# A change to a kernel

A Trainium2 kernel in raw Bass. Each change is traced through the code before it is run; then its result is given, and at the end why.

## The inputs

From the reference program:

~~~python
kernel_name = 'mk_macaron_d2_jaxref_r8_332c07'
~~~

The reference program's inputs, by name, type and shape:

~~~text
L0_attn_x: float32 [4, 1024, 128]
L0_attn_w_qkv: float32 [3072, 128]
L0_attn_w_out: float32 [128, 1024]
L0_attn_b_out: float32 [128]
L0_ffn_ln1_weight: float32 [128]
L0_ffn_ln1_bias: float32 [128]
L0_ffn_ln2_weight: float32 [128]
L0_ffn_ln2_bias: float32 [128]
L0_ffn_qkv_weight: float32 [192, 128]
L0_ffn_proj_weight: float32 [128, 128]
L0_ffn_router_weight: float32 [8, 128]
L0_ffn_moe_w1: float32 [8, 128, 256]
L0_ffn_moe_w2: float32 [8, 256, 128]
L1_attn_A: float32 [32, 32]
L1_attn_Bm: float32 [32, 128]
L1_attn_C: float32 [128, 32]
L1_attn_D: float32 [128, 128]
L1_attn_ln_w: float32 [128]
L1_attn_ln_b: float32 [128]
L1_attn_W1: float32 [512, 128]
L1_attn_b1: float32 [512]
L1_attn_W2: float32 [128, 512]
L1_attn_b2: float32 [128]
L1_ffn_w1: float32 [512, 128]
L1_ffn_b1: float32 [512]
L1_ffn_w2: float32 [128, 512]
L1_ffn_b2: float32 [128]
~~~

## The kernel

This version passes the check below. Parts that the changes do not touch are left out, as marked.

~~~python
import concourse.bass as bass
from concourse import mybir
from contextlib import ExitStack
F32 = mybir.dt.float32
F16 = mybir.dt.float16
U32 = mybir.dt.uint32
ALU = mybir.AluOpType
ACT = mybir.ActivationFunctionType
AX = mybir.AxisListType
NB, SEQ, D = 4, 1024, 128
GROUPS = SEQ // 128
EPS = 1e-5
MASKED = -1e30
ONE = 1
# ... lines 15 to 21 left out
FC = 4
STATE = 32
def causal_moe_ffn(nc, S, tag, s_weights, weights_loaded):
# ... lines 25 to 28 left out
    with ExitStack() as ctx:
# ... lines 30 to 34 left out
        def sem(name):
            sems.append(ctx.enter_context(nc.semaphore(f"{tag}_{name}")))
# ... lines 37 to 50 left out
        after = sb("after", [128, NB, D])
# ... lines 52 to 73 left out
        def grp(t, g):
            return t[:, bass.ds(g, 1), :, :].rearrange("p a s d -> p (a s) d")
        with nc.Block() as block:
            @block.sync
            def _(sp):
# ... lines 79 to 81 left out
            def _(pool):
# ... lines 83 to 123 left out
            def _(act):
# ... lines 125 to 182 left out
            def _(pe):
# ... lines 184 to 187 left out
                def p_turn1(g):
# ... lines 189 to 191 left out
                def p_qkv(g):
# ... lines 193 to 197 left out
                def p_turn2(g):
# ... lines 199 to 201 left out
                def p_proj(g):
# ... lines 203 to 207 left out
                def p_turn3(g):
                    pe.wait_ge(s_xn2, ONE + g + 1)
                    turn_tiles(xn2, s_turn3)
                def p_router(g, b):
# ... lines 212 to 263 left out
            def _(dve):
# ... lines 265 to 349 left out
                def v_weights(g, b):
                    dve.wait_ge(s_gexp, ONE + g + 1)
                    dve.tensor_reduce(gsmall[:, 1, :], gate[:, :, :], AX.X, ALU.add)
                    dve.drain()
                    dve.reciprocal(gsmall[:, 2, :], gsmall[:, 1, :])
                    dve.drain()
                    dve.scalar_tensor_tensor(gate[:, :, :], gate[:, :, :], 0.5,
                                             gsmall[:, 2, :].unsqueeze(2).broadcast_to([128, NB, EXPERTS]),
                                             ALU.mult, ALU.mult)
                    dve.drain()
                    for s in range(NB):
                        dve.max(top[:, s, :], gate[:, s, :])
                    dve.drain()
                    for s in range(NB):
                        dve.max_index(topi[:, s, :], top[:, s, :], gate[:, s, :])
                    dve.drain()
                    dve.tensor_copy(topf[:, :, :], topi[:, :, :])
                    dve.drain()
                    ids = expert_ids[:, :].unsqueeze(1).unsqueeze(1).broadcast_to([128, NB, TOP_K, EXPERTS])
                    best = lambda t: t[:, :, 0:TOP_K].unsqueeze(3).broadcast_to([128, NB, TOP_K, EXPERTS])
                    dve.tensor_tensor(pick[:, :, :, :], ids, best(topf), ALU.is_equal)
                    dve.drain()
                    dve.tensor_tensor(pick[:, :, :, :], pick[:, :, :, :], best(top), ALU.mult)
                    dve.drain()
                    dve.tensor_tensor(weight[b][:, :, :], pick[:, :, 0, :], pick[:, :, 1, :], ALU.add)
                    dve.drain()
                def add_expert(g, b, e):
                    dve.wait_ge(s_down, ONE + EXPERTS * g + e + 1)
                    dve.wait_ge(s_add, ONE + EXPERTS * g + e)
                    xg = grp(x, g)
                    for s in range(NB):
                        last = dve.scalar_tensor_tensor(xg[:, s, :], down[e % 2][:, s * 128:(s + 1) * 128],
                                                        weight[b][:, s, e:e + 1], xg[:, s, :],
                                                        ALU.mult, ALU.add)
                    last.then_inc(s_add, 1)
                def residual(g):
                    xg = grp(x, g)
                    dve.scalar_tensor_tensor(xg, after[:, :, :], 0.5, xg, ALU.mult, ALU.add)
                    dve.drain()
                def between(g, b, e, front, back):
                    if e == 0 and back:
                        v_values(g + 1)
                    if e == 1 and back:
                        v_heads(g + 1)
                    if e == 2 and front:
                        v_norm1(g + 2, b)
                    if e == 3 and back:
                        v_after(g + 1, 1 - b)
                    if e == 4 and back:
                        v_norm2(g + 1)
                        residual(g + 1)
                    if e == 5 and front:
                        v_scores(g + 2)
                    if e == 6 and front:
                        v_shift(g + 2)
                    if e == 6 and back:
                        v_logits(g + 1)
                    if e == 7 and back:
                        v_weights(g + 1, 1 - b)
                def group(g, b, front, back):
                    if front:
                        v_stats(g + 2)
                    for e in range(EXPERTS):
                        add_expert(g, b, e)
                        between(g, b, e, front, back)
# ... lines 415 to 451 left out
def routed_ffn_and_recurrence(nc, S, out, s_store):
# ... lines 453 to 458 left out
    with ExitStack() as ctx:
# ... lines 460 to 480 left out
        after = sb("after", [128, NB, D])
# ... lines 482 to 489 left out
        NORMS, FFNS = ("a", "p", "r", "z"), ("a", "r", "z")
# ... lines 491 to 498 left out
        mixed, resid = sb("mixed", [128, NB, D]), sb("resid", [128, NB, D])
        hidden = {k: [sb(f"h_{k}{c}", [128, 512]) for c in range(FC)] for k in FFNS}
        sgn = sb("sgn", [128, 2, FC, 128])
        alpha = sb("alpha", [128, FC + 1])
        scan = [bank(f"scan{i}") for i in range(2)]
# ... lines 504 to 510 stand in the diff
        s_stats, s_root = sem("stats_done"), sem("root_done")
        s_stats2, s_root2 = sem("stats2_done"), sem("root2_done")
        s_xn1, s_turn1, s_ln1T = sem("xn1_done"), sem("turned1"), sem("ln1T_done")
# ... lines 514 to 523 left out
        k_nT = {k: sem(f"nT_{k}") for k in NORMS}
# ... lines 525 to 527 left out
        k_x = {k: sem(f"x_{k}") for k in FFNS}
        s_step, s_tanh, s_out, s_zero = sem("step_product"), sem("tanh_done"), sem("mixed_product"), sem("zero_state")
        s_sign, s_bin, s_bturn, s_bready = (ctx.enter_context(nc.semaphore(n)) for n in
                                            ("m_signs", "m_binarised", "m_bin_turned", "m_bin_ready"))
        first = [sum(NB - u for u in range(t)) for t in range(NB)]
        bw1 = S["bin1"][:, :].rearrange("p (c d) -> p c d", d=D)
        bw2 = S["bin2"][:, :].rearrange("p (c h) -> p c h", h=128)
        def real(g):
            return 0 <= g < GROUPS
        def clip(g):
            return min(max(g, 0), GROUPS)
# ... lines 539 to 547 stand in the diff
                for s in sems:
                    sp.sem_inc(s, ONE)
                for g in range(GROUPS):
                    sp.wait_ge(k_x["z"], ONE + g + 1)
# ... lines 552 to 555 left out
            def _(pool):
                def power(out_, in_):
                    pool.tensor_tensor(out_, in_, minus_half[:, 0:NB], ALU.pow)
# ... lines 559 to 589 left out
                def rsqrt(k, g):
                    pool.wait_ge(k_stats[k], ONE + g + 1)
                    pool.wait_ge(k_xn[k], ONE + g)
                    pool.tensor_tensor(kroot[k][:, 0, :], kmv[k][:, :, 1], epsilon[:, 0:NB], ALU.add)
                    pool.drain()
                    pool.tensor_tensor(kroot[k][:, 1, :], kroot[k][:, 0, :], minus_half[:, 0:NB],
                                       ALU.pow).then_inc(k_root[k], 1)
                def routed(m, g):
                    if real(m + 2):
                        a1(m + 2)
                    if real(g - 1):
                        rsqrt("r", g - 1)
# ... lines 602 to 609 left out
                rsqrt("a", 0)
                a1(3)
                a2(2)
# ... lines 613 to 626 stand in the diff
                    for s in range(NB):
                        dve.bn_stats(stats[:, s, :], grp(g)[:, s, :])
                    dve.drain()
# ... lines 630 to 632 left out
                def v_norm1(g):
                    dve.wait_ge(s_root, ONE + g + 1)
                    dve.wait_ge(s_turn1, ONE + g)
                    for s in range(NB):
                        dve.tensor_scalar(hs[g % 2][:, s, :], grp(g)[:, s, :], mv[:, s, 0:1], roots[:, 1, s:s + 1],
                                          ALU.subtract, ALU.mult)
                    for s in range(NB):
                        last = dve.tensor_scalar(xn1[:, s, :], grp(g)[:, s, :], mv[:, s, 0:1], roots[:, 4, s:s + 1],
# ... lines 641 to 708 left out
                def v_weights(g):
# ... lines 710 to 734 left out
                def add_expert(g, e):
                    dve.wait_ge(s_down, ONE + EXPERTS * g + e + 1)
                    dve.wait_ge(s_add, ONE + EXPERTS * g + e)
                    for s in range(NB):
                        last = dve.scalar_tensor_tensor(grp(g)[:, s, :], down[:, s * 128:(s + 1) * 128],
                                                        weight[g % 2][:, s, e:e + 1], grp(g)[:, s, :],
                                                        ALU.mult, ALU.add)
                    last.then_inc(s_add, 1)
                def residual(g):
                    dve.scalar_tensor_tensor(grp(g), after[:, :, :], 0.5, grp(g), ALU.mult, ALU.add)
                    dve.drain()
                def k_statistics(k, g, src):
                    for s in range(NB):
                        dve.bn_stats(kstats[k][:, s, :], src[:, s, :])
                    dve.drain()
                    for s in range(NB):
                        last = dve.bn_aggr(kmv[k][:, s, :], kstats[k][:, s, :])
                    last.then_inc(k_stats[k], 1)
                def k_norm(k, g, src):
                    dve.wait_ge(k_root[k], ONE + g + 1)
                    dve.wait_ge(k_turn[k], ONE + g)
                    for s in range(NB):
                        last = dve.tensor_scalar(xn[k][g % 2][:, s, :], src[:, s, :], kmv[k][:, s, 0:1],
                                                 kroot[k][:, 1, s:s + 1], ALU.subtract, ALU.mult)
                    last.then_inc(k_xn[k], 1)
                def v_nT(k, g):
                    dve.wait_ge(k_turn[k], ONE + g + 1)
                    src = misc(k, g)
                    if k == "p":
                        dve.tensor_copy(nT[k][g % 2][:, :].rearrange("p (t s) -> p s t", s=NB),
                                        src[:, :].rearrange("p (s t) -> p s t", s=NB)).then_inc(k_nT[k], 1)
                        return
                    dve.wait_ge(k_up[k], ONE + FC * g)
                    if k == "r":
                        dve.tensor_scalar(nT[k][0][:, :], src[:, :], S["lnw_rnn"], S["lnb_rnn"],
                                          ALU.mult, ALU.add).then_inc(k_nT[k], 1)
                    else:
                        dve.tensor_copy(nT[k][0][:, :], src[:, :]).then_inc(k_nT[k], 1)
                def v_update_bin(k, g):
                    dve.wait_ge(k_down[k], ONE + g + 1)
                    dve.scalar_tensor_tensor(resid[:, :, :], misc(k, g)[:, :].rearrange("p (s d) -> p s d", d=D), 0.5,
                                             rows[:, 3, :].unsqueeze(1).broadcast_to([128, NB, D]), ALU.mult, ALU.add)
                    dve.drain()
                    dve.tensor_tensor(grp(g), grp(g), resid[:, :, :], ALU.add).then_inc(k_x[k], 1)
                    dve.drain()
                def v_mix(g):
                    dve.wait_ge(s_out, ONE + g + 1)
                    dve.tensor_tensor(mixed[:, :, :], post_misc[:, :].rearrange("p (s d) -> p s d", d=D),
                                      xn["p"][g % 2][:, :, :], ALU.add)
                    dve.drain()
                    k_statistics("r", g, mixed)
                def v_resid(g):
                    y = xn["r"][0]
                    dve.drain()
                    dve.tensor_tensor(resid[:, :, :], y[:, :, :],
                                      rows[:, 0, :].unsqueeze(1).broadcast_to([128, NB, D]), ALU.mult)
                    dve.drain()
                    dve.tensor_tensor(resid[:, :, :], resid[:, :, :],
                                      rows[:, 1, :].unsqueeze(1).broadcast_to([128, NB, D]), ALU.add)
                    dve.drain()
                    dve.tensor_tensor(grp(g), grp(g), resid[:, :, :], ALU.add)
                    dve.drain()
                def v_update_mlp(g):
                    dve.wait_ge(k_down["r"], ONE + g + 1)
                    dve.tensor_tensor(grp(g), post_misc[:, :].rearrange("p (s d) -> p s d", d=D), grp(g),
                                      ALU.add).then_inc(k_x["r"], 1)
                    dve.drain()
                def bin_signs():
# ... lines 803 to 809 left out
                    for i, w in enumerate((bw1, bw2)):
# ... lines 811 to 815 left out
                    for i, w in enumerate((bw1, bw2)):
# ... lines 817 to 819 left out
                def bin_weights():
                    for i, (n, b) in enumerate((("bin1", post_misc), ("bin2", pre_misc))):
                        dve.wait_ge(s_bturn, i + 1)
                        dve.tensor_copy(S[n][:, :], b[:, :]).then_inc(s_bready, 1)
                def routed(m, g):
                    front, back, own, post = real(m + 2), real(m + 1), real(m), real(g - 1)
                    if front:
# ... lines 827 to 833 stand in the diff
                    if post:
                        v_mix(g - 1)
                    if (m, g) == (1, -1):
                        v_nT("a", 0)
                    if own:
                        add_expert(m, 1)
                    if back:
                        v_heads(m + 1)
                    if own:
                        add_expert(m, 2)
                    if front:
                        v_norm1(m + 2)
                    if post:
# ... lines 847 to 870 stand in the diff
                        add_expert(m, 6)
                    if (m, g) == (1, -1):
                        v_nT("p", 0)
# ... lines 874 to 904 stand in the diff
                bin_signs()
                v_norm1(0)
                bin_weights()
# ... lines 908 to 932 stand in the diff
                k_statistics("z", g - 1, grp(g - 1))
                k_norm("z", g - 1, grp(g - 1))
                v_nT("z", g - 1)
                v_update_bin("z", g - 1)
# ... lines 937 to 940 left out
            def p_turn1(pe, f):
# ... lines 942 to 944 left out
            def p_qkv(pe, f, s):
# ... lines 946 to 950 left out
            def p_turn2(pe, j):
# ... lines 952 to 955 left out
            def p_proj(pe, j):
# ... lines 957 to 961 left out
            def p_turn3(pe, j):
                pe.wait_ge(s_xn2, ONE + j + 1)
                pe.wait_ge(s_qkv, ONE + NB * clip(j + 2))
                turn_tiles(xn2, s_turn3, turn)
            def p_router(pe, j):
# ... lines 967 to 972 left out
            def up_whole(pe, m, c, g):
                pe.wait_ge(s_h, ONE + CHUNKS * m + max(c - 1, 0))
                if c < 2:
                    pe.wait_ge(k_h["a"], ONE + FC * clip(g + 1))
                    pe.wait_ge(k_h["r"], ONE + FC * clip(g - 1))
                    pe.wait_ge(k_h["z"], ONE + FC * clip(g - 2))
                nc.tensor.matmul(up[c % 2][:, :], w1[:, c * 128:(c + 1) * 128], x2T[m % 2][:, :],
                                 start=True, stop=True).then_inc(s_up, 1)
            def up_half(pe, m, c, half, g):
                if half == 0:
                    pe.wait_ge(s_h, ONE + CHUNKS * m + max(c - 1, 0))
                    if c < 2:
                        pe.wait_ge(k_h["a"], ONE + FC * clip(g + 1))
                        pe.wait_ge(k_h["r"], ONE + FC * clip(g - 1))
                        pe.wait_ge(k_h["z"], ONE + FC * clip(g - 2))
                part = slice(256 * half, 256 * half + 256)
                ins = nc.tensor.matmul(up[c % 2][:, part], w1[:, c * 128:(c + 1) * 128], x2T[m % 2][:, part],
# ... lines 990 to 992 left out
            def down_tile(pe, m, e, s):
# ... lines 994 to 1001 left out
            def k_turn_tiles(pe, k, g):
                pe.wait_ge(k_xn[k], ONE + g + 1)
                if k == "a":
                    pe.wait_ge(k_nT["p"], ONE + g)
                    if g == 0:
                        pe.wait_ge(s_bready, 2)
# ... lines 1008 to 1015 stand in the diff
                    pe.wait_ge(k_nT[k], ONE + g + 1)
                if (k, g) == ("a", 0):
                    pe.wait_ge(s_bready, 2)
# ... lines 1019 to 1021 left out
                elif before is None:
                    m = clip(g + 2 if k == "a" else GROUPS)
# ... lines 1024 to 1026 left out
                    pe.wait_ge(k_h["r"], ONE + FC * (clip(g - 2) if k == "a" else g if k == "r" else clip(g + 1)))
                    pe.wait_ge(k_h["z"], ONE + FC * (clip(g - 3) if k == "a" else clip(g - 1) if k == "r" else g))
                else:
                    pe.wait_ge(k_h[before[0]], ONE + FC * before[1] + c + 2)
            def k_up_whole(pe, k, g, c, before):
                ring_free(pe, k, g, c, before)
                nc.tensor.matmul(up_bank(k, g, c)[:, :], W1[k][:, c * 128:(c + 1) * 128], nT[k][0][:, :],
                                 start=True, stop=True).then_inc(k_up[k], 1)
            def k_up_half(pe, k, g, c, half, before):
                if half == 0:
                    ring_free(pe, k, g, c, before)
                part = slice(256 * half, 256 * half + 256)
                ins = nc.tensor.matmul(up_bank(k, g, c)[:, part], W1[k][:, c * 128:(c + 1) * 128], nT[k][0][:, part],
                                       start=True, stop=True)
                if half:
                    ins.then_inc(k_up[k], 1)
# ... lines 1043 to 1049 stand in the diff
                                           W2[k][:, c * 128:(c + 1) * 128], start=(c == 0), stop=(c == FC - 1))
                if s == NB - 1:
                    ins.then_inc(k_down[k], 1)
            def input_product(pe, g):
                pe.wait_ge(k_nT["p"], ONE + g + 1)
                pe.wait_ge(k_h["a"], ONE + FC)
                for s in range(NB):
                    part = slice(128 * s, 128 * (s + 1))
                    nc.tensor.matmul(scan[g % 2][0:STATE, part], rnnB[:, :], nT["p"][g % 2][:, part], start=(s == 0),
                                     stop=False, skip_group_check=True)
            def mix_tiles(pe, g, part):
                if part == 0:
# ... lines 1062 to 1067 stand in the diff
                    nc.tensor.matmul(dst, state[g % 2][0:STATE, :].rearrange("p (t s) -> p s t", s=NB)[:, s, :],
                                     rnnC[:, :], start=True, stop=False)
                    ins = nc.tensor.matmul(dst, nT["p"][g % 2][:, :].rearrange("p (t s) -> p s t", s=NB)[:, s, :],
# ... lines 1071 to 1096 stand in the diff
                ups = lambda e: [(up_half, (m, c, half, g)) for c in (2 * e, 2 * e + 1) for half in range(2)
                                 if real(m) and e < EXPERTS]
                order = []
                if real(m):
                    order += [(up_whole, (m, c, g)) for c in range(4)]
                    order += [(down_tile, (m, 0, s)) for s in range(NB)]
                if real(g - 2) and g - 2 != GROUPS - 2:
                    order += [(k_turn_tiles, ("z", g - 2))]
                if real(g - 1):
                    order += [(mix_tiles, (g - 1, i)) for i in range(2)]
                for e in range(EXPERTS):
                    if e:
                        order += ups(e + 1)
                    if real(m) and e:
# ... lines 1111 to 1151 stand in the diff
                def run(order):
                    for f, args in order:
                        f(pe, *args)
                def body(g):
                    b = g % 2
                    plan = slots(g)
                    for t in range(128):
                        last = state[b][:, NB * (t - 1):NB * t] if t else state[1 - b][:, 512 - NB:512]
                        pe.wait_ge(s_tanh, ONE + 128 * g + t)
                        nc.tensor.matmul(scan[b][0:STATE, NB * t:NB * (t + 1)], rnnA[:, :], last, start=False,
                                         stop=(t == 127), skip_group_check=True).then_inc(s_step, 1)
                        run([(f, args) for at, f, args in plan if at == t])
                p_turn1(pe, 0)
                for i, b in enumerate((post_misc, pre_misc)):
# ... lines 1166 to 1169 left out
                for s in range(NB):
                    p_qkv(pe, 0, s)
                run(routed_order(-1, -9))
                run(routed_order(0, -9))
                order = routed_order(1, -9)
                cut = [next(n for n, (f, args) in enumerate(order) if f is down_tile and args[1] == e) for e in (1, 3, 6)]
                run(order[:cut[0]])
                k_turn_tiles(pe, "a", 0)
                run(order[cut[0]:cut[1]])
                for c in range(FC):
                    for half in range(2):
                        k_up_half(pe, "a", 0, c, half, None)
                for s in range(NB):
                    k_down_tile(pe, "a", 0, s)
                run(order[cut[1]:cut[2]])
                k_turn_tiles(pe, "p", 0)
                run(order[cut[2]:])
                input_product(pe, 0)
                pe.wait_ge(s_zero, ONE + 1)
                for g in range(GROUPS):
                    body(g)
# ... lines 1191 to 1214 stand in the diff
                    act.wait_ge(s_turn1, ONE + f + 1)
                    act.wait_ge(s_q, ONE + NB * f)
                    nc.scalar.activation(ln1T[:, :], turn[:, :], ACT.Identity, bias=lnb1[:, :],
# ... lines 1218 to 1241 left out
                def k_gelu(k, g, c, half):
# ... lines 1243 to 1245 left out
                    part = slice(256 * half, 256 * half + 256)
                    ins = nc.scalar.activation(hidden[k][c][:, part], up_bank(k, g, c)[:, part], ACT.Gelu,
# ... lines 1248 to 1250 left out
                def plan_of(g):
                    p, plan = [], slots(g)
                    def until(at, f, *args):
                        return min([at, 127] + [t for t, f_, args_ in plan if f_ is f and args_[:len(args)] == args])
                    for at, f, args in plan:
                        if f is up_whole:
                            p.append((at, gelu, args[:2]))
                        elif f is k_up_whole:
                            p.append((at, k_gelu, args[:3] + (0,)))
                            p.append((at, k_gelu, args[:3] + (1,)))
                        elif f is up_half and args[2]:
                            m, c = args[:2]
                            p.append((until(until(at + 1, down_tile, m, c // 2), up_half, m, c + 2), gelu, (m, c)))
                        elif f is p_turn2:
                            p.append((until(at + 2, p_proj), a_headsT, args))
                        elif f is p_turn1:
                            p.append((until(at + 2, p_qkv), a_ln1T, args))
                        elif f is p_qkv:
                            p.append((until(until(at + 1, p_qkv, args[0], args[1] + 1), p_turn3), a_qkv, args))
# ... lines 1270 to 1276 stand in the diff
                    if real(g + 3):
                        p.append((127, a_gexp, (g + 3,)))
                    return p
                def body(g):
# ... lines 1281 to 1284 left out
                    for t in range(128):
                        act.wait_ge(s_step, ONE + 128 * g + t + 1)
                        nc.scalar.activation(state[b][0:STATE, NB * t:NB * (t + 1)], scan[b][0:STATE, NB * t:NB * (t + 1)],
                                             ACT.Tanh).then_inc(s_tanh, 1)
                        for at, f, args in plan:
                            if min(at, 127) == t:
                                f(*args)
                def group(m, inside):
# ... lines 1293 to 1310 stand in the diff
                    if real(m + 1):
                        a_gexp(m + 1)
                for i, w in enumerate((bw1, bw2)):
# ... lines 1314 to 1317 left out
                a_exp(0)
                group(-1, False)
                group(0, False)
# ... lines 1321 to 1327 stand in the diff
HEADS, HD, BLK, LEVELS = 16, 64, 16, 5
HH = HEADS // 2
FINE = SEQ // BLK
NBLK = [FINE // 2 ** (l + 1) for l in range(1, LEVELS + 1)]
BASE = [FINE + sum(NBLK[:l]) for l in range(LEVELS)]
QBLK = 96
assert BASE[-1] + NBLK[-1] == QBLK - 1
COLS = [SEQ // 2 ** l for l in range(LEVELS + 1)]
COL0 = [sum(COLS[:l]) for l in range(LEVELS + 1)]
# ... lines 1337 to 1341 left out
def attention_layouts(f):
# ... lines 1343 to 1347 left out
    for half in range(2):
        sel[p, half, i, head + HH * half] = 1
    selT = sel.transpose(3, 1, 2, 0).reshape(HEADS, -1)
    own = np.zeros((128, 2, HEADS), np.float32)
    for half in range(2):
        own[p, half, head + HH * half] = 1
    return {
# ... lines 1355 to 1358 left out
        "att_own": own.reshape(128, -1),
# ... lines 1360 to 1368 left out
def attention_memory(nc, ctx, A, load):
# ... lines 1370 to 1374 left out
    for i, n in enumerate(ATT_W):
# ... lines 1376 to 1378 left out
def hierarchical_attention(nc, S, att):
# ... lines 1380 to 1382 left out
    with ExitStack() as ctx:
        sb = lambda n, shape, dt=F32: ctx.enter_context(nc.sbuf_tensor("at_" + n, shape, dt))
        bank = lambda n: ctx.enter_context(nc.psum_tensor("at_" + n, [128, 512], F32))
# ... lines 1386 to 1391 left out
        xT = sb("xT", [128, sum(COLS)])
# ... lines 1393 to 1416 left out
        RING = 4
        ring = [bank(f"ring{i}") for i in range(RING)]
# ... lines 1419 to 1434 left out
        def mn_parts(k):
# ... lines 1436 to 1438 left out
            return [(b, slice(0, 512), slice(512 * j, 512 * (j + 1)), up[:, N_AT + 4:N_AT + 5])
                    for j, b in enumerate(mn_banks[k])]
# ... lines 1441 to 1461 left out
        def weight_use(u):
            c, r = divmod(u, 4)
            half, part = divmod(r, 2)
            return A_ORDER[c], half, 16 * A_ORDER[c] + 8 * part
        with nc.Block() as block:
            @block.sync
            def _(sp):
# ... lines 1469 to 1471 left out
            def _(pool):
# ... lines 1473 to 1502 left out
            def _(act):
# ... lines 1504 to 1533 left out
                def hi_xm(s, c, h):
# ... lines 1535 to 1540 left out
                    nc.scalar.activation(XH[c % 2][:, :, h, :], ring[n % RING][:, :].rearrange("p (q i) -> p q i", i=BLK),
# ... lines 1542 to 1562 left out
                def weights_out(s, u):
                    _, half, q = weight_use(u)
# ... lines 1565 to 1625 left out
            def _(pe):
# ... lines 1627 to 1645 left out
                def xm(s, c, h):
# ... lines 1647 to 1650 left out
                    pe.wait_ge(s_xlo, ONE + 48 * s + max(n - RING + 1, 0))
# ... lines 1652 to 1676 left out
                def denominators(s, coarse):
                    pe.wait_ge(s_sums, ONE + 2 * s + coarse + 1)
                    q, n = (FINE, QBLK - FINE) if coarse else (0, FINE)
                    for i in range(BLK):
                        b, at = divmod(n * i, 512)
# ... lines 1682 to 1706 left out
                def apply_weights(s, ck, half):
# ... lines 1708 to 1713 left out
                    pe.wait_ge(s_ylo, ONE + 32 * s + max(n - RING + 1, 0))
# ... lines 1715 to 1779 left out
            def _(dve):
# ... lines 1781 to 1849 left out
                def all_levels(s):
# ... lines 1851 to 1857 left out
                    for l in range(1, LEVELS + 1):
                        n, b = NBLK[l - 1], BASE[l - 1] - FINE
                        at = spots(den, l)
# ... lines 1861 to 1896 left out
                def weights_out(s, u):
                    _, half, q = weight_use(u)
# ... lines 1899 to 1990 left out
                def factors(i, k):
                    part = slice(16 * i, 16 * i + 16)
# ... lines 1993 to 2034 left out
def macaron_kernel(nc, A, out, phases):
    with ExitStack() as ctx:
# ... lines 2037 to 2063 left out
        with nc.Block() as block:
            @block.sync
            def _(sp):
                for s in range(NB):
                    sp.dma_start(S["x"][:, :, s, :], A["x"][s].rearrange("(g p) d -> p g d", p=128)).then_inc(s_first, 16)
                for loads, signal in ((first, s_first), (experts, s_experts), (others, s_others)):
                    for dst, src in loads:
                        sp.dma_start(dst[tuple(slice(None) for _ in dst.shape)], src).then_inc(signal, 16)
                sp.wait_ge(s_first, 16 * (NB + len(first)))
            @block.vector
            def _(dve):
# ... lines 2075 to 2078 left out
        for i, ph in enumerate(phases):
            if ph != "ffn" or i > 0:
                with nc.Block() as block:
                    @block.sync
                    def _(sp):
# ... lines 2084 to 2093 left out
        with nc.Block() as block:
            @block.sync
            def _(sp):
# ... lines 2097 to 2136 left out
~~~

## The check

Each version is built for the chip and then run in the instruction-level simulator with its race detector on. The run must end, and the outputs must be finite and agree with the reference within bounds. A version can fail by a data race, a semaphore race, a deadlock, NaN or inf, wrong values, a read of memory that it has not written, or a refusal by the build. The simulator fills memory that was never written with NaN and refuses most reads of bytes that still belong to an earlier tile.

## Change 1, to the kernel above

~~~diff
--- before.py
+++ after.py
@@ -504,7 +504,8 @@
         up, down, turn = [bank(f"up{i}") for i in range(2)], bank("down"), bank("turn")
         post_misc, pre_misc = bank("post_misc"), bank("pre_misc")
         RING = [up[0], up[1], down]
-        FIRST = {"a": 0, "r": FC, "z": 2 * FC}
+        FIRST = {"a": 0, "r": FC, "z": 2 * FC, ("r", GROUPS - 2): 3 * FC, ("z", GROUPS - 2): 4 * FC, ("r", GROUPS - 1): 0,
+                 ("z", GROUPS - 1): FC}
         W1 = {"a": S["bin1"], "r": S["mlp1"], "z": S["bin1"]}
         W2 = {"a": S["bin2"], "r": S["mlp2"], "z": S["bin2"]}
         BIAS = {"a": 0, "r": FC, "z": 0}
@@ -539,9 +540,9 @@
         def grp(g):
             return x[:, g, :, :]
         def misc(k, g):
-            return pre_misc if k in ("a", "p") or (k, g) == ("z", GROUPS - 2) else post_misc
+            return pre_misc if k in ("a", "p") or (k, g) in (("z", GROUPS - 3), ("z", GROUPS - 2)) else post_misc
         def up_bank(k, g, c):
-            return (post_misc, scan[1])[c % 2] if (k, g) == ("a", 0) else RING[(FIRST[k] + c) % 3]
+            return (post_misc, scan[1])[c % 2] if (k, g) == ("a", 0) else RING[(FIRST.get((k, g), FIRST[k]) + c) % 3]
         with nc.Block() as block:
             @block.sync
             def _(sp):
@@ -613,14 +614,20 @@
                 rsqrt("p", 0)
                 query_key(3)
                 rsqrt("a", 1)
-                for g in range(GROUPS + 1):
+                for g in range(GROUPS - 2):
                     routed(g + 2, g)
                     if real(g + 2):
                         rsqrt("a", g + 2)
-                    if real(g + 1):
-                        rsqrt("p", g + 1)
+                    rsqrt("p", g + 1)
                     if real(g - 1):
                         rsqrt("z", g - 1)
+                g = GROUPS - 2
+                rsqrt("r", g - 1)
+                rsqrt("p", g + 1)
+                rsqrt("z", g - 1)
+                for g in (GROUPS - 1, GROUPS):
+                    rsqrt("r", g - 1)
+                    rsqrt("z", g - 1)
             @block.vector
             def _(dve):
                 def v_stats(g):
@@ -827,7 +834,7 @@
                         v_stats(m + 2)
                     if own:
                         add_expert(m, 0)
-                    if real(g - 2) and g - 2 != GROUPS - 2:
+                    if real(g - 2):
                         v_nT("z", g - 2)
                     if back:
                         v_values(m + 1)
@@ -847,24 +854,23 @@
                         k_norm("r", g - 1, mixed)
                     if own:
                         add_expert(m, 3)
+                        add_expert(m, 4)
                     if back:
                         v_after(m + 1)
-                    if post and g < GROUPS:
+                    if post:
                         v_nT("r", g - 1)
+                    if (m, g) == (1, -1):
+                        v_update_bin("a", 0)
+                        k_statistics("p", 0, grp(0))
                     if own:
-                        add_expert(m, 4)
+                        add_expert(m, 5)
                     if back:
                         v_norm2(m + 1)
                         residual(m + 1)
                     if real(g + 1) and g >= 0:
                         v_nT("a", g + 1)
-                    if post and g < GROUPS:
+                    if post:
                         v_resid(g - 1)
-                    if (m, g) == (1, -1):
-                        v_update_bin("a", 0)
-                        k_statistics("p", 0, grp(0))
-                    if own:
-                        add_expert(m, 5)
                     if (m, g) == (1, -1):
                         k_norm("p", 0, grp(0))
                     if own:
@@ -874,31 +880,60 @@
                     if own:
                         add_expert(m, 7)
                         dve.drain()
-                    if back:
+                def logits_and_scores(m):
+                    if real(m + 1):
                         v_logits(m + 1)
-                    if front:
+                    if real(m + 2):
                         v_scores(m + 2)
                         v_shift(m + 2)
                 def dense(g):
                     if real(g + 2):
                         k_statistics("a", g + 2, grp(g + 2))
                         k_norm("a", g + 2, grp(g + 2))
-                    if real(g + 1):
-                        v_update_bin("a", g + 1)
-                        k_statistics("p", g + 1, grp(g + 1))
-                        k_norm("p", g + 1, grp(g + 1))
+                    logits_and_scores(g + 2)
+                    v_update_bin("a", g + 1)
+                    k_statistics("p", g + 1, grp(g + 1))
+                    k_norm("p", g + 1, grp(g + 1))
                     if real(g - 1):
                         v_update_mlp(g - 1)
                         k_statistics("z", g - 1, grp(g - 1))
-                    if real(g + 1):
-                        v_nT("p", g + 1)
+                    v_nT("p", g + 1)
                     if real(g - 1):
                         k_norm("z", g - 1, grp(g - 1))
                     if real(g - 2):
                         v_update_bin("z", g - 2)
+                    if real(g + 3):
+                        v_weights(g + 3)
+                def last_but_one(g):
+                    v_nT("a", g + 1)
+                    v_nT("z", g - 2)
+                    v_mix(g - 1)
+                    k_norm("r", g - 1, mixed)
+                    v_update_bin("a", g + 1)
+                    v_nT("r", g - 1)
+                    k_statistics("p", g + 1, grp(g + 1))
+                    v_resid(g - 1)
+                    k_norm("p", g + 1, grp(g + 1))
+                    v_nT("p", g + 1)
+                    v_update_mlp(g - 1)
+                    k_statistics("z", g - 1, grp(g - 1))
+                    k_norm("z", g - 1, grp(g - 1))
+                    v_update_bin("z", g - 2)
+                def last(g):
+                    v_nT("z", g - 2)
+                    v_mix(g - 1)
+                    k_norm("r", g - 1, mixed)
+                    v_update_bin("z", g - 2)
+                    v_nT("r", g - 1)
+                    v_resid(g - 1)
+                    v_update_mlp(g - 1)
+                    k_statistics("z", g - 1, grp(g - 1))
+                    k_norm("z", g - 1, grp(g - 1))
+                    v_nT("z", g - 1)
+                    v_update_bin("z", g - 1)
                 for half in state:
-                    last = dve.memset(half[:, :], 0.0)
-                last.then_inc(s_zero, 1)
+                    zeroed = dve.memset(half[:, :], 0.0)
+                zeroed.then_inc(s_zero, 1)
                 dve.memset(scores[:, :, :, :], MASKED)
                 dve.drain()
                 v_stats(0)
@@ -908,25 +943,26 @@
                 v_scores(0)
                 v_shift(0)
                 routed(-1, -9)
+                logits_and_scores(-1)
                 v_weights(0)
                 routed(0, -9)
+                logits_and_scores(0)
                 v_weights(1)
                 k_statistics("a", 0, grp(0))
                 k_norm("a", 0, grp(0))
                 routed(1, -1)
+                logits_and_scores(1)
                 v_weights(2)
                 k_statistics("a", 1, grp(1))
                 k_norm("a", 1, grp(1))
-                for g in range(GROUPS):
+                for g in range(GROUPS - 2):
                     routed(g + 2, g)
                     dense(g)
-                    if real(g + 3):
-                        v_weights(g + 3)
+                last_but_one(GROUPS - 2)
+                last(GROUPS - 1)
                 g = GROUPS
-                v_nT("z", g - 2)
                 v_mix(g - 1)
                 k_norm("r", g - 1, mixed)
-                v_update_bin("z", g - 2)
                 v_nT("r", g - 1)
                 v_resid(g - 1)
                 v_update_mlp(g - 1)
@@ -1008,8 +1044,9 @@
                 elif k == "p":
                     pe.wait_ge(k_x["a"], ONE + g + 1)
                 elif k == "z":
-                    pe.wait_ge(k_x["z"], ONE + (g if g != GROUPS - 2 else 0))
-                    pe.wait_ge(k_nT["p"], ONE + clip(g + 2))
+                    pe.wait_ge(k_x["z"], ONE + g)
+                    if misc(k, g) is pre_misc:
+                        pe.wait_ge(k_nT["p"], ONE + GROUPS)
                 turn_tiles(xn[k][g % 2], k_turn[k], misc(k, g))
             def ring_free(pe, k, g, c, before):
                 if c == 0:
@@ -1043,7 +1080,7 @@
             def k_down_tile(pe, k, g, s):
                 if s == 0:
                     pe.wait_ge(k_h[k], ONE + FC * (g + 1))
-                    if k == "z" and g < GROUPS - 2:
+                    if k == "z" and misc(k, g) is post_misc and g < GROUPS - 1:
                         pe.wait_ge(k_x["r"], ONE + g + 2)
                 for c in range(FC):
                     ins = nc.tensor.matmul(misc(k, g)[:, s * 128:(s + 1) * 128], hidden[k][c][:, s * 128:(s + 1) * 128],
@@ -1062,6 +1099,7 @@
                     pe.wait_ge(s_tanh, ONE + 128 * (g + 1))
                     pe.wait_ge(k_nT["z"], ONE + clip(g if g < GROUPS - 1 else g - 1))
                     pe.wait_ge(k_x["z"], ONE + clip(g - 1))
+                    pe.wait_ge(k_x["r"], ONE + g)
                     pe.wait_ge(k_h["a"], ONE + FC)
                 for s in (2 * part, 2 * part + 1):
                     dst = post_misc[:, s * 128:(s + 1) * 128]
@@ -1071,26 +1109,23 @@
                                            rnnD[:, :], start=False, stop=True)
                 if part:
                     ins.then_inc(s_out, 1)
-            NS = {up_whole: 900, k_up_whole: 900, up_half: 480, down_tile: 500, k_turn_tiles: 1000, p_turn1: 1000, p_turn2: 1000, p_turn3: 1000,
-                  p_qkv: 740, p_proj: 1000, p_router: 500, k_up_half: 480, k_down_tile: 1000, input_product: 900,
-                  mix_tiles: 1000}
             def between(e, m, f, j, g):
                 out_ = []
-                if e == 2 and real(j):
+                if e == 3 and real(j):
                     out_ += [(p_turn2, (j,))]
-                if e == 3 and real(j):
+                if e == 4 and real(j):
                     out_ += [(p_proj, (j,))]
-                if e == 3 and real(g - 1):
+                if e == 4 and real(g - 1):
                     out_ += [(k_turn_tiles, ("r", g - 1))]
-                if e == 4 and real(f):
+                if e == 5 and real(f):
                     out_ += [(p_turn1, (f,))]
-                if e == 4 and g >= 0 and real(g + 1):
+                if e == 5 and g >= 0 and real(g + 1):
                     out_ += [(k_turn_tiles, ("a", g + 1))]
-                if e == 5 and real(f):
+                if e == 6 and real(f):
                     out_ += [(p_qkv, (f, s)) for s in range(NB)]
-                if e == 6 and real(j):
+                if e == 7 and real(j):
                     out_ += [(p_turn3, (j,))]
-                if e == 7 and real(j):
+                if e == 7 and real(j) and g < 0:
                     out_ += [(p_router, (j,))]
                 return out_
             def routed_order(m, g):
@@ -1111,41 +1146,62 @@
                         order += [(down_tile, (m, e, s)) for s in range(NB)]
                     order += between(e, m, m + 2, m + 1, g)
                 return order
+            def k_ups(k, i, before, cs):
+                return [(k_up_half, (k, i, c, half, before)) for c in cs for half in range(2)]
+            def k_run(k, i, before, cs):
+                return [(k_up_whole, (k, i, c, before)) for c in cs]
+            def k_downs(k, i, part):
+                return [(k_down_tile, (k, i, s)) for s in part]
             def dense_order(g):
-                a, r, z = (k if real(i) else None for k, i in (("a", g + 1), ("r", g - 1), ("z", g - 2)))
-                ups = lambda k, i, before, cs: [(k_up_half, (k, i, c, half, before)) for c in cs for half in range(2)
-                                                if k]
-                wholes = lambda k, i, before, cs: [(k_up_whole, (k, i, c, before)) for c in cs if k]
-                downs = lambda k, i, part: [(k_down_tile, (k, i, s)) for s in part if k]
-                ra, rr = ("a", g + 1) if a else None, ("r", g - 1)
-                order = wholes(a, g + 1, None, range(3))
-                order += ups(a, g + 1, None, (3,))
-                order += ups(r, g - 1, ra, (0, 1))
-                order += downs(a, g + 1, range(NB))
-                order += ups(r, g - 1, ra, (2, 3))
-                order += ups(z, g - 2, rr, (0,))
-                order += downs(r, g - 1, (0, 1))
-                order += ups(z, g - 2, rr, (1,))
-                order += downs(r, g - 1, (2, 3))
-                order += ups(z, g - 2, rr, (2,))
-                if a:
-                    order += [(k_turn_tiles, ("p", g + 1))]
-                order += ups(z, g - 2, rr, (3,))
-                if a:
-                    order += [(input_product, (g + 1,))]
-                order += downs(z, g - 2, range(NB))
+                a, r, z = ("a", g + 1), ("r", g - 1), ("z", g - 2)
+                order = k_run(*a, None, range(FC))
+                if real(g + 3):
+                    order += [(p_router, (g + 3,))]
+                if real(g - 1):
+                    order += k_ups(*r, a, (0, 1))
+                order += k_downs(*a, range(NB))
+                if real(g - 1):
+                    order += k_ups(*r, a, (2, 3))
+                if real(g - 2):
+                    order += k_ups(*z, r, (0,))
+                if real(g - 1):
+                    order += k_downs(*r, (0, 1))
+                if real(g - 2):
+                    order += k_ups(*z, r, (1,))
+                if real(g - 1):
+                    order += k_downs(*r, (2, 3))
+                if real(g - 2):
+                    order += k_ups(*z, r, (2,))
+                order += [(k_turn_tiles, ("p", g + 1))]
+                if real(g - 2):
+                    order += k_ups(*z, r, (3,))
+                order += [(input_product, (g + 1,))]
+                if real(g - 2):
+                    order += k_downs(*z, range(NB))
                 return order
+            def last_orders(g):
+                r, z = ("r", g - 1), ("z", g - 2)
+                if g == GROUPS - 2:
+                    a = ("a", g + 1)
+                    order = [(k_turn_tiles, a)] + k_run(*a, None, range(FC)) + [(k_turn_tiles, z)]
+                    order += [(mix_tiles, (g - 1, i)) for i in range(2)] + k_downs(*a, range(NB)) + [(k_turn_tiles, r)]
+                    order += k_ups(*r, a, range(FC)) + k_ups(*z, r, (0,)) + k_downs(*r, (0, 1)) + [(k_turn_tiles, ("p", g + 1))]
+                    order += k_ups(*z, r, (1,)) + k_downs(*r, (2, 3)) + k_ups(*z, r, (2, 3)) + [(input_product, (g + 1,))]
+                    return order + k_downs(*z, range(NB))
+                late = ("z", g - 1)
+                order = [(k_turn_tiles, z)] + k_run(*z, None, range(FC)) + [(mix_tiles, (g - 1, i)) for i in range(2)]
+                order += k_downs(*z, range(NB)) + [(k_turn_tiles, r)] + k_ups(*r, z, range(FC)) + k_downs(*r, range(NB))
+                return order + [(k_turn_tiles, late)] + k_ups(*late, r, range(FC)) + k_downs(*late, range(NB))
             def slots(g):
-                order = routed_order(g + 2, g) + dense_order(g)
-                tied = lambda n: n > 0 and (order[n][0] in (up_whole, k_up_whole) and order[n - 1][0] is order[n][0]
-                                            or order[n][0] is down_tile and order[n][1][1] == 0)
-                total = sum(NS[f] for n, (f, _) in enumerate(order) if not tied(n))
-                at, slot, out_ = 0, 0, []
+                order = routed_order(g + 2, g) + dense_order(g) if real(g + 2) else last_orders(g)
+                runs = (up_whole, k_up_whole)
+                slot, out_ = 0, []
                 for n, (f, args) in enumerate(order):
-                    if not tied(n):
-                        slot = int(128 * (at + NS[f] / 2) / total) if n else 0
-                        at += NS[f]
+                    tied = n > 0 and (f in runs and order[n - 1][0] is f or n < 8 and f is down_tile)
+                    if n and not tied:
+                        slot += 1
                     out_.append((slot, f, args))
+                assert slot < 127
                 return out_
             @block.tensor
             def _(pe):
@@ -1191,24 +1247,10 @@
                 g = GROUPS
                 mix_tiles(pe, g - 1, 0)
                 mix_tiles(pe, g - 1, 1)
-                k_turn_tiles(pe, "z", g - 2)
-                for c in range(FC):
-                    for half in range(2):
-                        k_up_half(pe, "z", g - 2, c, half, None)
-                for s in range(NB):
-                    k_down_tile(pe, "z", g - 2, s)
-                k_turn_tiles(pe, "r", g - 1)
-                for c in range(FC):
-                    for half in range(2):
-                        k_up_half(pe, "r", g - 1, c, half, ("z", g - 2))
-                for s in range(NB):
-                    k_down_tile(pe, "r", g - 1, s)
-                k_turn_tiles(pe, "z", g - 1)
-                for c in range(FC):
-                    for half in range(2):
-                        k_up_half(pe, "z", g - 1, c, half, ("r", g - 1))
-                for s in range(NB):
-                    k_down_tile(pe, "z", g - 1, s)
+                for k, before in (("r", ("z", g - 2)), ("z", ("r", g - 1))):
+                    k_turn_tiles(pe, k, g - 1)
+                    run(k_ups(k, g - 1, before, range(FC)))
+                    run(k_downs(k, g - 1, range(NB)))
             @block.scalar
             def _(act):
                 def a_ln1T(f):
@@ -1270,7 +1312,7 @@
                         elif f is p_turn3:
                             p.append((until(at + 2, p_router), a_x2T, args))
                         elif f is k_up_half and args[3]:
-                            p += [(until(at + 1 + half, k_down_tile, args[0]), k_gelu, args[:3] + (half,))
+                            p += [(until(at + 1 + half, k_down_tile, *args[:2]), k_gelu, args[:3] + (half,))
                                   for half in range(2)]
                     if real(g + 4):
                         p.append((127, a_exp, (g + 4,)))
@@ -1293,18 +1335,18 @@
                     for c in range(CHUNKS):
                         if real(m):
                             gelu(m, c)
-                        if c == 7 and real(m + 1):
+                        if c == 9 and real(m + 1):
                             a_headsT(m + 1)
                         if c == 7 and inside:
                             for cc in range(FC):
                                 for half in range(2):
                                     k_gelu("a", 0, cc, half)
-                        if c == 9 and real(m + 2):
+                        if c == 13 and real(m + 2):
                             a_ln1T(m + 2)
-                        if c == 11 and real(m + 2):
+                        if c == 15 and real(m + 2):
                             for s in range(NB):
                                 a_qkv(m + 2, s)
-                        if c == 13 and real(m + 1):
+                        if c == 15 and real(m + 1):
                             a_x2T(m + 1)
                     if real(m + 2):
                         a_exp(m + 2)
@@ -1321,7 +1363,7 @@
                 group(1, True)
                 for g in range(GROUPS):
                     body(g)
-                for k, g in (("z", GROUPS - 2), ("r", GROUPS - 1), ("z", GROUPS - 1)):
+                for k, g in (("r", GROUPS - 1), ("z", GROUPS - 1)):
                     for c in range(FC):
                         for half in range(2):
                             k_gelu(k, g, c, half)
~~~

### Trace

**Step 1. Hunks in order.**
- `FIRST` gains entries for r and z at groups 6 and 7, read by `up_bank`. This affects ring banks up0, up1 and down.
- `misc`: z5 joins z6 in `pre_misc`.
- Pool: the steady loop ends at g=5; r5, p7, z5, then r6, z6, r7, z7 are written out.
- Vector `routed`: expert adds move, and logits/scores leave for `logits_and_scores`.
- Vector tail: `last_but_one(6)`, `last(7)`, then the r7/z7 remainder. `last` as a variable becomes `zeroed`.
- `k_turn_tiles`, `k_down_tile`, `mix_tiles`: waits on `k_x` and `k_nT` change.
- `between`: events move one expert later, and the steady router moves into `dense_order`.
- `dense_order`, `last_orders`, `slots`: new order, one slot per untied item.
- Tensor and Scalar tails shrink; the `until` key becomes `*args[:2]`; the prologue's Scalar order shifts.

**Step 2. Does each work item appear once on every engine?**
GROUPS is 8.
- Pool rsqrt a: the prologue gives 0 and 1, the loop 2..7. For p: 0, 1..6, then 7. For r: 0..4, 5, 6, 7. z is the same.
- Vector z updates: `dense` gives 0..3, `last_but_one` z4, `last` z5 and z6, the end z7.
- Tensor z turns: z0..z3 in the routed orders, z4 at g=6, z5 and z6 at g=7, z7 in the tail.
- Scalar z5, r6 and z6 come from body 7's plan, and the tail has r7 and z7.

Counts agree everywhere.

**Step 3. Ring at the end.**
Position mod 3 gives the bank.
- g=6: a7 at 0..3, r5 at 4..7, z4 at 8..11.
- g=7: z5 at 8..11 with banks down, up0, up1, down; r6 at 12..15; z6 at 16..19.

`k_h[before[0]], ONE + FC * before[1] + c + 2` covers the user three positions back whenever positions are contiguous. z5 with `before` None waits for `k_h["r"]` through r5 and `k_h["z"]` through z4.

Question: r7 starts at 0, not 20. Its c=0 uses up0, last used by z6 chunk 2, while the printed wait covers only chunks 0 and 1. Tensor itself has already waited in `k_down_tile` z6 on `ONE + FC * (g + 1)`, which is all of z6's gelus, so the bank is free. z7 at 4 follows r7 contiguously. The lines covering c=3 are left out; their form is unchanged.

**Step 4. post_misc and pre_misc, g=6.**
- Turn a7 into pre_misc waits `k_nT["p"]` for p0..p6.
- Turn z4 into post_misc waits for z3's update.
- Mix 5 waits for nT z4, z3's update and, newly, `k_x["r"], ONE + g`, which is r0..r4.
- Turn r5 needs `k_xn["r"]`, incremented after `v_mix(5)` read the bank.
- r5 downs follow its ups, which need `k_nT["r"]`.
- Turn p7 waits `k_x["a"]` for a7.
- z4 downs wait `k_x["r"]` at 6, hence r5's read.

All closed by named waits.

**Step 5. g=7 and the tail.**
- Turn z5 into pre_misc waits z4's update and `ONE + GROUPS` on `k_nT["p"]`, so p7 has been read.
- Mix 6 into post_misc waits z4's update, at `clip(5)`, and r5's.
- z5 downs overwrite pre_misc only after its ups saw nT z5.
- Turn z6 waits for z5's update.
- Mix 7 waits r0..r6; z6 sits in the other bank.
- Turn z7 needs `k_xn["z"]`, which follows r7's update of x.

No two accesses meet here.

**Step 6. Deadlock in g=6 and 7, Vector against Tensor.**
- g=6 Vector: nT a7, nT z4, mix 5, norm r5, update a7, nT r5, stats p7, resid, norm p7, nT p7, update r5, z5, update z4.
- Tensor: turn a7, ups, turn z4, mix 5, downs a7, turn r5, r ups, half the r downs, turn p7, the rest of r, input product, z4 downs.

`v_nT("p")` needs turn p7, which needs norm p7, already issued. r5's last downs do not need nT p7. Input product needs it and has it. Pool's r5, p7, z5 matches Vector's statistics order.

- g=7: nT z5, mix 6, norm r6, update z5 (downs z5 precede turn r6), nT r6, and so on.

No cycle.

**Step 7. Slots and Scalar.**
Routed slots after slot 0, for g=2..5: 24 up halves, 28 downs, at most 10 inserts, 3 for z turn and mix, making 65. Dense: 1+1+4+4+4+2+2+2+2+2+1+2+1+4=32. The sum 97 is below 127, so the assertion holds.

Slot 0 holds four ups and expert 0's downs. Tensor issues step 0 first, Scalar does tanh 0 and then gelus 0..3, so chunk 3's wait is met. The four tied a-ups work likewise: chunk 3 needs chunk 0's gelu in the same slot.

`a_x2T`: turn3 at n, a-run at n+1, router at n+2; `until` gives n+2, where Scalar acts after tanh. In g=7, r6's chunk 3 gelus are capped at its own downs' slot, and the matmul issued there comes after that step. With two z groups in one plan, the old key would have matched z5's downs for z6; `*args[:2]` separates them.

**Step 8. Prologue group 1.**
Tensor: ups 8 and 9, a0 ups and downs, downs 3, turn2, ups 10 and 11, downs 4, proj, and so on. Scalar: gelu 7, a0's gelus, gelu 9, headsT. Chunk 11 needs gelu 9, which precedes headsT, and turn2 was issued before that.

`a_ln1T` after gelu 13 needs turn1 after downs 5, which need gelus 10 and 11. `a_qkv` and `a_x2T` after gelu 15 need ups 14 and 15, issued before downs 6, and `a_x2T` needs turn3 after downs 7. Vector's `v_update_bin("a", 0)` after add 4 needs a0 downs, issued before downs 3. `k_norm("p", 0)` after add 5 feeds turn p0 before downs 6. Pool: a2(2), p0, query_key(3), a 1, consistent with scores at the end of the group.

**Step 9. New Vector neighbours.**
Adds 3 and 4 are now adjacent on the same x. The vector-engine page of the Trainium skill warns that program order does not protect a read after write; `dve.wait_ge(s_add, ONE + EXPERTS * g + e)` does. Add 7 keeps its drain before statistics a. `k_norm` reads `kmv` after Pool's root, itself after `k_stats`. `v_resid` starts with a drain after norm r. `zeroed` leaves the name `last` to the function in the printed Vector scope.

**Step 10. Delayed router and scores.**
Router g+3 now follows the a-run. Its bank and waits are left out, as are those of `v_logits`. Vector order still puts `v_logits(g+3)` before the next `v_heads`, on which the next turn2 plausibly depends. `a_gexp` and `a_exp` stay at 127, and `v_weights(g+3)` follows all dense work, so no circular wait shows.

**Step 11. Weighing.**
No printed line yields a fault. The riskiest new access is z5 in pre_misc, overlapping p7; `pe.wait_ge(k_nT["p"], ONE + GROUPS)` closes it. Second is r7 on the non-contiguous ring, closed by z6's down wait. The remaining doubt is the unseen router bank. The forecast is that the version passes.

Verdict before the run: it passes the check (chance of passing: 80 in 100).

### Result

The version passed the check.

## Why change 1 passed

A near version deadlocked:

~~~text
DeadlockException: Deadlock detected!
simulate(): machine quiescent with 41 timeline(s) still parked — deadlock:
  core 0 I-10542: parked on SemWait { wait: SyncWait { sync_type: semaphore, id: 228, ant_name: Some("m_down_z"), wait_mode: sem_ge_imm, wait_value: Some(7), wait_reg: None }, receive_overhead_ns: 7 }
  core 0 I-14766: parked on SemWait { wait: SyncWait { sync_type: semaphore, id: 233, ant_name: Some("m_tanh_done"), wait_mode: sem_ge_imm, wait_value: Some(903), wait_reg: None }, receive_overhead_ns: 29 }
[cut]
~~~

From that version to this one:

~~~diff
--- before.py
+++ after.py
@@ -1313,5 +1313,5 @@
                             p.append((until(at + 2, p_router), a_x2T, args))
                         elif f is k_up_half and args[3]:
-                            p += [(until(at + 1 + half, k_down_tile, args[0]), k_gelu, args[:3] + (half,))
+                            p += [(until(at + 1 + half, k_down_tile, *args[:2]), k_gelu, args[:3] + (half,))
                                   for half in range(2)]
                     if real(g + 4):
~~~

Body 7 is where this could most easily have broken: `last_orders(7)` puts two z groups, z5 and z6, into one plan. Scalar places the gelus of the half ups with `until`, which takes the smallest of the proposed slot, 127 and the slots of all matching items in the plan, earlier ones included. The key `*args[:2]` matches kind and group, so z6's gelus are capped by z6's own down tiles.

The near version matched `args[0]`, only `"z"`. In body 7 the slots are: turn z5 at 0, the tied run of z5 ups at 1, mix tiles at 2 and 3, z5 downs at 4 to 7. Hence z6's gelus were pulled back to slot 4. There Scalar waits for z6's ups, which Tensor issues much later.

The message fits. `m_tanh_done` 903 is `ONE + 128 * 7 + 6`: Tensor before step 6 lacks tanh 5, because Scalar stopped in step 4's plan. `m_down_z` 7 is `ONE + g + 1` for z5: Vector's `v_update_bin("z", 5)` waits for the down tile of slot 7, which Tensor never reaches. The printed part of the message does not show Scalar's own wait; that it is on z6's ups follows from the plan's order, though the wait lines of `k_gelu` are left out.

The deciding rule comes from the code: Scalar runs its plan in order, so a gelu planned before its matmul blocks the tanh that Tensor needs.

On a chip. No chip run of this version is shown, and a pass in the simulator leaves that open.

The trace in hindsight. The forecast was right. Step 7 decided it: it states that the old key "would have matched z5's downs for z6" and that `*args[:2]` separates them, which the near version's deadlock confirms. Step 11 nevertheless ranks z5 in `pre_misc` and the r7 ring as the risks and leaves this one out.

One number is false. Step 4 says z4 downs "wait `k_x["r"]` at 6"; `ONE + g + 2` with g = 4 is 7, six updates above `ONE`. The conclusion about r5 stands.

The slot sums 65, 32 and 97 recount correctly. Step 3 (chunk 3's wait) and step 10 (router bank, logits waits, "plausibly") rest on left-out lines; the pass settles those doubts for the simulator only.

To carry over. When a change puts two groups of one kind into one engine's static plan, check every lookup that places work by kind alone: it can pull the later group's work ahead of its producer and block an in-order queue.
